# A change to a kernel

A Trainium2 kernel in raw Bass. Each change is traced through the code before it is run; then its result is given, and at the end why.

## The inputs

From the reference program:

~~~python
kernel_name = 'mk_xattn_seq_d2_seqx_r4_7123b8'
~~~

The reference program's inputs, by name, type and shape:

~~~text
x: float32 [8, 112, 512]
ctx_2048: float32 [8, 375, 512]
mask_Bx1xSxS2_ff0: float32 [8, 1, 112, 375]
L0_xattn_Wq: float32 [512, 512]
L0_xattn_bq: float32 [512]
L0_xattn_Wk: float32 [512, 128]
L0_xattn_bk: float32 [128]
L0_xattn_Wv: float32 [512, 128]
L0_xattn_bv: float32 [128]
L0_xattn_Wo: float32 [512, 512]
L0_xattn_bo: float32 [512]
L0_xattn_gamma: float32 [512]
L0_xattn_beta: float32 [512]
L1_xattn_ln1_scale: float32 [512]
L1_xattn_ln1_offset: float32 [512]
L1_xattn_wq1: float32 [512, 2048]
L1_xattn_bq1: float32 [2048]
L1_xattn_wk1: float32 [512, 2048]
L1_xattn_bk1: float32 [2048]
L1_xattn_wv1: float32 [512, 2048]
L1_xattn_bv1: float32 [2048]
L1_xattn_wo1: float32 [2048, 512]
L1_xattn_bo1: float32 [512]
L1_xattn_bias_k1: float32 [1, 1, 16, 128]
L1_xattn_bias_v1: float32 [1, 1, 16, 128]
L1_xattn_ln2_scale: float32 [512]
L1_xattn_ln2_offset: float32 [512]
L1_xattn_wq2: float32 [512, 2048]
L1_xattn_bq2: float32 [2048]
L1_xattn_wk2: float32 [512, 2048]
L1_xattn_bk2: float32 [2048]
L1_xattn_wv2: float32 [512, 2048]
L1_xattn_bv2: float32 [2048]
L1_xattn_wo2: float32 [2048, 512]
L1_xattn_bo2: float32 [512]
L1_xattn_bias_k2: float32 [1, 1, 16, 128]
L1_xattn_bias_v2: float32 [1, 1, 16, 128]
L1_xattn_ln_mlp_scale: float32 [512]
L1_xattn_ln_mlp_offset: float32 [512]
L1_xattn_w_fc1: float32 [512, 2048]
L1_xattn_b_fc1: float32 [2048]
L1_xattn_w_fc2: float32 [2048, 512]
L1_xattn_b_fc2: float32 [512]
~~~

## The kernel

This version passes the check below. Parts that the changes do not touch are left out, as marked.

~~~python
from contextlib import ExitStack
import concourse.bass as bass
from concourse import mybir
F32 = mybir.dt.float32
F32R = mybir.dt.float32r
ALU = mybir.AluOpType
ACT = mybir.ActivationFunctionType
AX_X = mybir.AxisListType.X
P = 128
B, L, S, D = 8, 112, 375, 512
HALVES = 2
HB = B // HALVES
T = HB * L
DC = D // P
SC = 3
KC = S // SC
SK = S + 1
NH0, HD0 = 32, 16
C0 = 4
HPC = NH0 // C0
KV2 = 2
ATT = 2
NH1, HD1 = 16, 128
G1 = 4
HPG = NH1 // G1
# ... lines 26 to 30 left out
PJ, SCR, TP = 3, 2, 2
PJ_C = HB * SC
PJ_CU = 15
PJ_W0 = PJ_C + C0 * PJ_CU
PJ_A = PJ_W0 + 6
PJ_GU = HPG + HB * (HPG + SC) + HB
PJ_AU = 6 + G1 * PJ_GU
PJ_M = PJ_A + ATT * PJ_AU
# ... lines 39 to 45 stand in the diff
MID_M = MID_A + ATT * MID_AU
MID_H = MID_M + HB + MLPG * HPG
K_UNIT = (1, 10, 11, 12)
PLACED = 2
SC_CU, SC_GU = HB * HPC, HB * HPG
SC_A = C0 * SC_CU
SC_H = SC_A + ATT * G1 * SC_GU
TP_CU = HB * HPC + HB
TP_A = C0 * TP_CU
TP_H = TP_A + ATT * G1 * SC_GU
O_A = C0 * HB
O_H = O_A + ATT * G1 * HB
WQ_H = C0 + ATT * G1 + MLPG
WK_H = C0 + ATT * G1
# ... lines 60 to 63 left out
RAW_W0 = RAW_C + 2 * C0
# ... lines 65 to 68 left out
assert PJ_H % PJ == 0 and PJ_A % PJ == 0 and PJ_GU % PJ == 0 and PJ_MU % PJ == 0
assert RAW_C % 2 == 0 and RAW_W0 % 2 == 0
PRM_LN = ATT * G1 * 16
PRM_B1 = PRM_LN + 3 * 8
# ... lines 73 to 82 stand in the diff
    bv_lo_dram = nc.dram_tensor("bv_lo_scratch", (ATT * G1, GW), F32, kind="Internal").ap()
    with ExitStack() as ctx:
        def sb(name, shape, dt=F32):
            return ctx.enter_context(nc.sbuf_tensor(name, shape, dt))
        def sem(name):
            return ctx.enter_context(nc.semaphore(name))
        ctx_hi = sb("ctx_hi", [P, DC, HB, SK], F32R)
        ctx_lo = sb("ctx_lo", [P, DC, HB, SK], F32R)
        h_hi = sb("h_hi", [P, DC, T], F32R)
        h_lo = sb("h_lo", [P, DC, T], F32R)
        qo_hi = sb("qo_hi", [P, 2 * HPG, T], F32R)
        qo_lo = sb("qo_lo", [P, 2 * HPG, T], F32R)
        k_hi = sb("k_hi", [P, HPG, SK], F32R)
        k_lo = sb("k_lo", [P, HPG, SK], F32R)
        v_hi = sb("v_hi", [P, SC * GW], F32R)
        v_lo = sb("v_lo", [P, SC * GW], F32R)
        probs = sb("probs", [P, HPG, 384])
        pt_hi = sb("pt_hi", [P, HPG, SC * L], F32R)
        pt_lo = sb("pt_lo", [P, HPG, SC * L], F32R)
# ... lines 102 to 106 left out
        o_nat = sb("o_nat", [P, HPC, HD0])
        prm = sb("prm", [P, PRM_N])
        cur = sb("cur", [P, 16])
        ln_cur = sb("ln_cur", [P, 8])
        neg_max = sb("neg_max", [P, HPC])
        row_sum = sb("row_sum", [P, 2, HPC])
        inv_sum = sb("inv_sum", [P, HPC])
# ... lines 114 to 118 left out
        probs_flat = probs[:].rearrange("p h n -> p (h n)")
        tmp = [probs_flat[:, 512 * i:512 * i + 512] for i in range(3)]
        xa = xacc[:].rearrange("p (b n) -> p b n", b=HB)
        mask_v = xacc[0:L, 0:HB * S].rearrange("p (b n) -> p b n", b=HB)
        q0_f32 = xacc[:, 1536:1536 + T]
# ... lines 124 to 129 stand in the diff
            "p (n k e) -> p n k e", k=KV2, e=2 * HD0)
        wv_flat = [w["v"][:].rearrange("p c n -> p (c n)") for w in (w_hi, w_lo)]
        ot0 = [w[:, 0:C0 * T].rearrange("p (c t) -> p c t", c=C0) for w in wv_flat]
        flat = {n: [w[n][:].rearrange("p c n -> p (c n)") for w in (w_hi, w_lo)] for n in "qkvo"}
        pj = [ctx.enter_context(nc.psum_tensor(f"pj{i}", [P, 512], F32)) for i in range(PJ)]
# ... lines 135 to 140 stand in the diff
        o_ready, o_mid, o_free = sem("o_ready"), sem("o_mid"), sem("o_free")
        max_ready, exp_ready = sem("max_ready"), sem("exp_ready")
        inv_ready, norm_ready = sem("inv_ready"), sem("norm_ready")
        raw_ready = [sem("raw_ready0"), sem("raw_ready1")]
# ... lines 145 to 150 left out
        q0_ready, v0c_ready, kbias_hi = sem("q0_ready"), sem("v0c_ready"), sem("kbias_hi")
        o_sum, o_inv, o_nat_ready = sem("o_sum"), sem("o_inv"), sem("o_nat_ready")
# ... lines 153 to 163 left out
        def _(sp):
# ... lines 165 to 167 left out
            def load(half_use, n, src, shape):
                slot = n % 2
                dst = raw[:, slot, 0:shape[0] * shape[1]]
                if shape[0] > 1:
                    dst = dst.rearrange("p (c n) -> p c n", c=shape[0])
# ... lines 173 to 277 left out
        def _(pe):
# ... lines 279 to 283 left out
            def transpose(dst, src, parts):
                return nc.tensor.transpose(dst, src, ident[0:parts, 0:parts])
            def q_stage(base, use, unit, width=GW):
                for h in range(width // P):
                    pe.wait_ge(pj_free, base + unit + h + 1)
                    for c in range(DC):
# ... lines 290 to 293 left out
                        last = three(pj[(unit + h) % PJ][:, 0:T], lhs,
                                     (h_hi[:, c, :], h_lo[:, c, :]), c == 0, c == DC - 1)
                    last.then_inc(pj_ready, 1)
            def out_stage(base, use, unit, src, ready, pad=1):
                for b in range(HB):
                    ready(b)
                    pe.wait_ge(pj_free, base + unit + b + 1)
                    for h in range(HPG):
                        if b == 0:
                            pe.wait_ge(w_ready["o"], use * DC + h + 1)
                        last = three(pj[(unit + b) % PJ][0:L, :],
# ... lines 305 to 307 left out
            def ln_stage(base, unit, nl):
                for b in range(HB):
                    pe.wait_ge(xn_ready, nl * HB + b + 1)
                    pe.wait_ge(pj_free, base + unit + b + 1)
                    for c in range(DC):
                        last = transpose(pj[(unit + b) % PJ][:, c * L:(c + 1) * L],
                                         tmp[0][0:L, c * P:(c + 1) * P], L)
                    last.then_inc(pj_ready, 3 if b == HB - 1 else 1)
            pe.wait_ge(setup_dve, 1)
            with pe.Fori(0, HALVES) as hf:
                pjb = hf * PJ_H
                for b in range(HB):
                    pe.wait_ge(ctx_ready, hf * (HB * DC) + (b + 1) * DC)
                    for s in range(SC):
                        unit = b * SC + s
                        pe.wait_ge(pj_free, pjb + unit + 1)
                        if unit == 0:
                            pe.wait_ge(w_ready["v"], hf * WV_H * DC + DC)
                        for c in range(DC):
                            last = three(pj[unit % PJ][0:KC, 0:P],
                                         [t[:, c, b, s * KC:(s + 1) * KC] for t in (ctx_hi, ctx_lo)],
                                         [f[:, c * P:(c + 1) * P] for f in flat["v"]],
                                         c == 0, c == DC - 1)
                        last.then_inc(pj_ready, 1)
                pe.wait_ge(tok_ready, hf * DC + DC)
                pe.sem_inc(pe_passed, 1)
                with pe.Fori(0, C0) as c8:
                    cpj = pjb + c8 * PJ_CU + PJ_C
                    csc = hf * SC_H + c8 * SC_CU
# ... lines 337 to 351 stand in the diff
                            if j == 0:
                                pe.wait_ge(pj_free, cpj + 1 + PJ)
                            pe.wait_ge(pj_free, cpj + unit + 1)
                            for e in range(2):
# ... lines 356 to 413 stand in the diff
                        pe.wait_ge(tp_free, hf * TP_H + TP_A + TP)
                out_stage(pjb + PJ_W0, hf * WO_H, 0, ot0, ready0, pad=3)
                with pe.Fori(0, ATT) as a:
                    apj = pjb + a * PJ_AU + PJ_A
                    ln_stage(apj, 0, hf * NL + a)
                    pe.wait_ge(pj_free, apj + 6 + PJ)
                    pe.sem_inc(pe_passed, 1)
                    with pe.Fori(0, G1) as g:
                        ag = a * G1 + g
                        gpj = apj + g * PJ_GU + 6
                        gsc = hf * SC_H + ag * SC_GU + SC_A
                        gtp = hf * TP_H + ag * SC_GU + TP_A
                        go = hf * O_H + ag * HB + O_A
                        use_k, use_v = hf * WK_H + ag + C0, hf * WV_H + ag + 1
                        def keys1(b, h):
                            unit = HPG + b * (HPG + SC) + h
                            pe.wait_ge(pj_free, gpj + unit + 1)
                            for c in range(DC):
                                if b == 0 and h == 0:
                                    pe.wait_ge(w_ready["k"], use_k * DC + c + 1)
                                last = three(pj[unit % PJ][:, 0:SK],
# ... lines 435 to 438 left out
                        def values1(b, s):
                            unit = HPG + b * (HPG + SC) + HPG + s
                            pe.wait_ge(pj_free, gpj + unit + 1)
                            for c in range(DC):
                                if b == 0 and s == 0:
                                    pe.wait_ge(w_ready["v"], use_v * DC + c + 1)
                                last = three(pj[unit % PJ][0:KC, :],
# ... lines 446 to 448 left out
                            last.then_inc(pj_ready, 1)
                        def scores1(b, h):
                            n = b * HPG + h
                            if h == 0:
                                pe.wait_ge(pj_free, gpj + HPG + b * (HPG + SC) + HPG + PJ)
                            pe.wait_ge(exp_ready, gsc + n + 1)
                            three(scores[n % SCR][0:L, 0:SK],
                                  [q[:, h, b * L:(b + 1) * L] for q in (qo_hi, qo_lo)],
                                  (k_hi[:, h, :], k_lo[:, h, :]), True, True).then_inc(sc_ready, 1)
                        def transpose1(b, h):
                            n = b * HPG + h
                            pe.wait_ge(norm_ready, (hf * ATT * G1 + ag) * SC_GU + n + 1)
                            pe.wait_ge(tp_free, gtp + n + 1)
                            for s in range(SC):
                                last = transpose(tp[n % TP][0:KC + 1, s * L:(s + 1) * L],
                                                 probs[0:L, h, s * KC:(s + 1) * KC + 1], L)
                            last.then_inc(tp_ready, 1)
                        def weigh1(b):
# ... lines 467 to 473 stand in the diff
                                    n = KC + 1 if s == SC - 1 else KC
                                    last = three(o_ps[:, h * L:(h + 1) * L],
                                                 [v[0:n, s, h * P:(h + 1) * P] for v in v1],
                                                 [q[0:n, h, s * L:(s + 1) * L] for q in (pt_hi, pt_lo)],
                                                 s == 0, s == SC - 1)
                            last.then_inc(o_ready, 1)
                        q_stage(gpj, hf * WQ_H + ag + C0, 0)
# ... lines 481 to 497 left out
                            scores1(b, 3)
                            values1(b, 2)
                        for h in range(HPG):
# ... lines 501 to 507 stand in the diff
                pe.wait_ge(pj_free, pjb + PJ_M + 6 + PJ)
                pe.sem_inc(pe_passed, 1)
                with pe.Fori(0, MLPG) as m:
                    mpj = pjb + m * PJ_MU + (PJ_M + 6)
                    q_stage(mpj, hf * WQ_H + m + (C0 + ATT * G1), 0)
                    def ready2(b):
                        if b == 0:
                            pe.wait_ge(pj_free, mpj + HPG + PJ)
                    out_stage(mpj, hf * WO_H + m + (1 + ATT * G1), HPG,
                              [q[:, 0:HPG, :] for q in (qo_hi, qo_lo)], ready2, pad=2)
        @block.scalar
        def _(act):
            def move(dst, src, ready, n, bias=None, mid=None):
                act.wait_ge(ready, n)
                if bias is None:
                    i = nc.scalar.activation(dst, src, ACT.Copy)
                else:
                    i = nc.scalar.activation(dst, src, ACT.Identity, bias=bias)
                if mid is not None:
                    i.then_inc(mid, 1)
            def ln_std(nn, which):
                act.wait_ge(ln_chain, nn * 9 + 8)
                nc.scalar.activation(std[0:L, :], mean_var[0:L, :, 1], ACT.Sqrt,
                                     bias=eps[0:L, which:which + 1]).then_inc(std_ready, 1)
            def ln_stage(nl):
                for b in range(HB):
                    act.wait_ge(ln_t, (nl * HB + b + 1) * 4)
                    nc.scalar.activation(h_hi[:, :, b * L:(b + 1) * L],
                                         tmp[1][:, 0:T].rearrange("p (c l) -> p c l", c=DC),
                                         ACT.Copy).then_inc(pj_mid, 1)
            act.wait_ge(setup_bv, 3)
            act.dma_start(bv_hi_dram, pt_hi[:].rearrange("p h n -> p (h n)")[0:8, 0:GW].bitcast(F32)).then_inc(setup_dma, 16)
            act.dma_start(bv_lo_dram, pt_lo[:].rearrange("p h n -> p (h n)")[0:8, 0:GW].bitcast(F32)).then_inc(setup_dma, 16)
            act.wait_ge(setup_dma, 80)
            act.sem_inc(out_done, 16)
            act.wait_ge(setup_pool, 2)
            for s in w_free.values():
                act.sem_inc(s, 1)
            with act.Fori(0, HALVES) as hf:
                pjb = hf * PJ_H
                act.wait_ge(out_done, hf * 16 + 16)
                act.dma_start(mask_v, mask[bass.ds(hf * HB, HB), :, :].rearrange("b p n -> p b n")).then_inc(mask_in, 16)
                for b in range(HB):
                    for s in range(SC):
                        unit = b * SC + s
                        move(v0[0][0:KC, unit, :], pj[unit % PJ][0:KC, 0:P], pj_ready, pjb + unit + 1,
                             mid=pj_mid)
                with act.Fori(0, C0) as c8:
                    cpj = pjb + c8 * PJ_CU + PJ_C
                    csc = hf * SC_H + c8 * SC_CU
                    ctp = hf * TP_H + c8 * TP_CU
# ... lines 559 to 568 stand in the diff
                        nc.scalar.activation(probs[0:L, h, 0:S], probs[0:L, h, 0:S], ACT.Exp,
                                             bias=neg_max[0:L, j:j + 1], scale=-1.0,
# ... lines 571 to 606 stand in the diff
                act.dma_start(probs_flat[0:L, :], rows_in[0:1, 0:3 * D].partition_broadcast(L)).then_inc(rows_ready, 16)
                ln_std(hf * 4, 0)
                with act.Fori(0, ATT) as a:
                    apj = pjb + a * PJ_AU + PJ_A
                    act.wait_ge(post_ln, hf * 12 + 12)
                    act.dma_start(tmp[2][0:L, :], rows_in[0:1, bass.ds((a + 3) * D, D)].partition_broadcast(L)).then_inc(rows_ready, 16)
                    ln_std(hf * 4 + a + 1, 1)
                    ln_stage(hf * NL + a)
                    with act.Fori(0, G1) as g:
                        ag = a * G1 + g
                        gpj = apj + g * PJ_GU + 6
                        gsc = hf * SC_H + ag * SC_GU + SC_A
                        gtp = hf * TP_H + ag * SC_GU + TP_A
                        go = hf * O_H + ag * HB + O_A
                        gg = hf * ATT * G1 + ag
                        def values1(b, s):
                            unit = HPG + b * (HPG + SC) + HPG + s
                            move(v1[0][0:KC, s, :], pj[unit % PJ][0:KC, :], pj_ready, gpj + unit + 1,
                                 mid=pj_mid)
                            if b == HB - 1 and s == SC - 1:
                                act.sem_inc(w_free["v"], 1)
                        def keys1(b, h):
                            unit = HPG + b * (HPG + SC) + h
                            move(k_hi[:, h, 0:S], pj[unit % PJ][:, 0:S], pj_ready, gpj + unit + 1,
                                 bias=cur[:, 4 + h:5 + h], mid=pj_mid)
                            if b == HB - 1 and h == HPG - 1:
                                act.sem_inc(w_free["k"], 1)
                        def exps1(b, h):
                            n = b * HPG + h
                            act.wait_ge(max_ready, gsc + n + 1 + SCR)
                            nc.scalar.activation(probs[0:L, h, 0:SK], scores[n % SCR][0:L, 0:SK], ACT.Exp,
                                                 bias=neg_max[0:L, h:h + 1],
# ... lines 639 to 643 left out
                        def out1(b):
                            act.wait_ge(o_ready, go + b + 1)
                            for h in range(HPG):
                                i = nc.scalar.activation(qo_hi[:, HPG + h, b * L:(b + 1) * L],
                                                         o_ps[:, h * L:(h + 1) * L], ACT.Identity,
                                                         bias=cur[:, 12 + h:13 + h])
# ... lines 650 to 698 left out
        def _(dve):
            def lo_of(dst, src, hi, mid, n, signal, k=1, bias=None):
                dve.wait_ge(mid, n)
                if bias is None:
                    i = nc.vector.tensor_tensor(dst, src, hi.bitcast(F32), ALU.subtract)
                else:
                    i = nc.vector.scalar_tensor_tensor(dst, src, bias, hi.bitcast(F32), ALU.add, ALU.subtract)
                i.then_inc(signal, k)
# ... lines 707 to 716 left out
            def ln_stage(base, unit, nn, nl, mid0, par):
# ... lines 718 to 727 left out
                for b in range(HB):
# ... lines 729 to 731 left out
                    for c in range(DC):
                        nc.vector.tensor_scalar(tmp[1][:, c * L:(c + 1) * L], bank[:, c * L:(c + 1) * L],
                                                ln_cur[:, c:c + 1], ln_cur[:, 4 + c:5 + c],
                                                ALU.mult, ALU.add).then_inc(ln_t, 1)
                    if b + 1 < HB:
                        normed(b + 1)
                    lo_of(h_lo[:, :, b * L:(b + 1) * L], tmp[1][:, 0:T].rearrange("p (c l) -> p c l", c=DC),
                          h_hi[:, :, b * L:(b + 1) * L], pj_mid, mid0 + b + 1, pj_free,
                          3 if b == HB - 1 else 1)
            def out_stage(base, unit, pad=1):
                for b in range(HB):
                    dve.wait_ge(pj_ready, base + unit + b + 1)
                    if b == HB - 1:
                        dve.sem_inc(w_free["o"], 1)
                    nc.vector.tensor_tensor(xa[0:L, b, :], pj[(unit + b) % PJ][0:L, :], xa[0:L, b, :],
                                            ALU.add).then_inc(pj_free, pad if b == HB - 1 else 1)
            def q_stage(base, mid0, done0):
                for h in range(HPG):
                    dve.wait_ge(pj_mid, mid0 + h + 1)
                    nc.vector.tensor_copy(qo_hi[:, h, :], tmp[h % 3][:, 0:T]).then_inc(qh_done, 1)
                    lo_of(qo_lo[:, h, :], tmp[h % 3][:, 0:T], qo_hi[:, h, :], qh_done, done0 + h + 1, pj_free)
            dve.wait_ge(setup_pool, 2)
            dve.sem_inc(pj_free, PJ)
# ... lines 755 to 761 stand in the diff
            q0 = prm[:, PRM_C:PRM_N].rearrange("p (c e) -> p c e", e=3)[:, :, 0]
            nc.vector.tensor_scalar(q0, q0, SCALE0, None, ALU.mult).then_inc(setup_dve, 1)
            rows8 = xa[0:ATT * G1, :, :]
            nc.vector.tensor_tensor(rows8[:, 2, :], rows8[:, 0, :], rows8[:, 1, :], ALU.subtract).then_inc(setup_bv, 1)
            dve.wait_ge(setup_bv, 1)
            row_hi = pt_hi[:].rearrange("p h n -> p (h n)")[0:8, 0:GW]
            row_lo = pt_lo[:].rearrange("p h n -> p (h n)")[0:8, 0:GW]
            nc.vector.tensor_copy(row_hi, rows8[:, 2, :]).then_inc(setup_bv, 1)
            dve.wait_ge(setup_bv, 2)
            nc.vector.tensor_tensor(row_lo, rows8[:, 2, :], row_hi.bitcast(F32), ALU.subtract).then_inc(setup_bv, 1)
            dve.wait_ge(setup_dve, 2)
            with dve.Fori(0, HALVES) as hf:
                pjb = hf * PJ_H
                midb = hf * MID_H
                dve.wait_ge(pj_free, pjb + PJ)
                nc.vector.memset(place_sel.bitcast(F32), 0.0).then_inc(sel_zero, 1)
                dve.wait_ge(sel_zero, hf + 1)
                for kv in range(KV2):
                    heads = ident[:, kv * 64:kv * 64 + 64].rearrange("p (j d) -> p j d", d=HD0)
                    for e in range(2):
                        for r in range(2):
                            at = 64 * kv + 32 * r + 16 * e
                            nc.vector.tensor_copy(place_sel[:, e, 4 * kv:4 * kv + 4, at:at + HD0], heads)
                for b in range(HB):
                    for s in range(SC):
                        unit = b * SC + s
                        lo_of(v0[1][0:KC, unit, :], pj[unit % PJ][0:KC, 0:P], v0[0][0:KC, unit, :],
                              pj_mid, midb + unit + 1, pj_free)
                with dve.Fori(0, C0) as c8:
                    cpj = pjb + c8 * PJ_CU + PJ_C
                    cmid = midb + c8 * MID_CU + MID_C
                    csc = hf * SC_H + c8 * SC_CU
                    ctp = hf * TP_H + c8 * TP_CU
                    co = hf * O_H + c8 * HB
# ... lines 796 to 820 stand in the diff
                        lo_of(dst[1], tp[n % TP][:, 0:L], dst[0], tp_mid, ctp + n + 1, tp_free,
                              bias=cur[:, 2:3])
                    dve.wait_ge(pj_ready, cpj + 1)
                    dve.wait_ge(pj_free, cpj + PJ)
                    dve.wait_ge(tp_free, ctp + TP)
                    nc.vector.tensor_copy(cur[:, 0:3], prm[:, bass.ds(c8 * 3 + PRM_C, 3)]).then_inc(cur_ready, 1)
                    dve.wait_ge(q0_ready, cc + 1)
                    nc.vector.tensor_copy(q0_split[0], q0_f32).then_inc(q0_hi, 1)
# ... lines 829 to 867 stand in the diff
                for b in range(HB):
                    nc.vector.tensor_tensor(xa[0:L, b, :], xa[0:L, b, :], tmp[0][0:L, :], ALU.add).then_inc(bias_added, 1)
                dve.wait_ge(bias_added, hf * 16 + 4)
                out_stage(pjb + PJ_W0, 0, pad=3)
                dve.sem_inc(w_free["v"], 1)
                dve.wait_ge(pj_free, pjb + PJ_A + PJ)
                ln_stats(hf * 4)
                for b in range(HB):
                    nc.vector.tensor_scalar(xa[0:L, b, :], xa[0:L, b, :], mean_var[0:L, b, 0:1],
                                            rstd[0:L, b:b + 1], ALU.subtract, ALU.mult).then_inc(post_ln, 1)
                for k, op in ((1, ALU.mult), (2, ALU.add)):
# ... lines 879 to 882 left out
                dve.sem_inc(dve_passed, 1)
                with dve.Fori(0, ATT) as a:
                    apj = pjb + a * PJ_AU + PJ_A
                    amid = midb + a * MID_AU + MID_A
                    dve.wait_ge(pj_free, apj + PJ)
                    ln_stage(apj, 0, hf * 4 + a + 1, hf * NL + a, amid,
                             prm[:, bass.ds(a * 8 + PRM_LN, 8)])
                    with dve.Fori(0, G1) as g:
                        ag = a * G1 + g
# ... lines 892 to 895 left out
                        go = hf * O_H + ag * HB + O_A
# ... lines 897 to 901 left out
                        def values1(b, s):
                            unit = HPG + b * (HPG + SC) + HPG + s
                            lo_of(v1[1][0:KC, s, :], pj[unit % PJ][0:KC, :], v1[0][0:KC, s, :], pj_mid,
                                  gmid + unit + 1, pj_free)
                        def max1(b, h):
                            n = b * HPG + h
                            dve.wait_ge(sc_ready, gsc + n + 1)
                            nc.vector.tensor_reduce(neg_max[0:L, h:h + 1], scores[n % SCR][0:L, 0:SK], AX_X,
                                                    ALU.max, negate=True).then_inc(max_ready, 1)
                        def norm1(b, h):
                            n = b * HPG + h
                            dve.wait_ge(exp_ready, gsc + n + 1 + SCR)
                            nc.vector.reciprocal(inv_sum[0:L, h:h + 1], row_sum[0:L, 0, h:h + 1]).then_inc(inv_ready, 1)
                            dve.wait_ge(inv_ready, gg + n + 1)
                            nc.vector.tensor_scalar(probs[0:L, h, 0:SK], probs[0:L, h, 0:SK],
                                                    inv_sum[0:L, h:h + 1], None, ALU.mult).then_inc(norm_ready, 1)
                        def split_p(b, h):
                            n = b * HPG + h
                            lo_of(pt_lo[0:KC + 1, h, :], tp[n % TP][0:KC + 1, 0:SC * L],
                                  pt_hi[0:KC + 1, h, :], tp_mid, gtp + n + 1, tp_free)
                        def out1(b):
                            dve.wait_ge(o_mid, go + b + 1)
                            for h in range(HPG):
                                cols = slice(b * L, (b + 1) * L)
                                i = nc.vector.scalar_tensor_tensor(
                                    qo_lo[:, HPG + h, cols], o_ps[:, h * L:(h + 1) * L], cur[:, 12 + h:13 + h],
# ... lines 928 to 934 stand in the diff
                        nc.vector.tensor_copy(k_hi[:, :, S:SK], kb).then_inc(kbias_hi, 1)
                        dve.wait_ge(kbias_hi, hf * ATT * G1 + ag + 1)
                        nc.vector.tensor_tensor(k_lo[:, :, S:SK], kb, k_hi[:, :, S:SK].bitcast(F32), ALU.subtract)
                        q_stage(gpj, gmid, (hf * (ATT * G1 + MLPG) + ag) * HPG)
# ... lines 939 to 964 left out
                        out_stage(gpj, PJ_GU - HB)
                mlp = pjb + PJ_M
                dve.wait_ge(pj_free, mlp + PJ)
                ln_stage(mlp, 0, hf * 4 + 3, hf * NL + ATT, midb + MID_M, prm[:, PRM_LN + 16:PRM_LN + 24])
# ... lines 969 to 975 stand in the diff
def kernel(**inputs):
    import numpy as np
    import concourse.bacc as bacc
    from concourse.bass_utils import run_bass_kernel_spmd
# ... lines 980 to 982 left out
    def columns(v, n):
        return v.reshape(n, P).T
    def both(name):
        return np.stack([i[f"{L1}{name}1"], i[f"{L1}{name}2"]])
    def rep_kv(a):
        s = a.shape[:-1]
        return np.repeat(a.reshape(*s, 8, 1, HD0), 4, axis=-2).reshape(*s, D)
# ... lines 990 to 996 left out
    rows = np.concatenate([i[L0 + "bo"], i[L0 + "gamma"], i[L0 + "beta"], i[L1 + "bo1"], i[L1 + "bo2"],
# ... lines 998 to 1017 left out
~~~

## The check

Each version is built for the chip and then run in the instruction-level simulator with its race detector on. The run must end, and the outputs must be finite and agree with the reference within bounds. A version can fail by a data race, a semaphore race, a deadlock, NaN or inf, wrong values, a read of memory that it has not written, or a refusal by the build. The simulator fills memory that was never written with NaN and refuses most reads of bytes that still belong to an earlier tile.

## Change 1, to the kernel above

~~~diff
--- before.py
+++ after.py
@@ -39,7 +39,7 @@
 PJ_MU = 9
 PJ_H = PJ_M + 6 + MLPG * PJ_MU
 MID_C = HB * SC
-MID_CU = HB
+MID_CU = HB + HPC // 2
 MID_A = MID_C + C0 * MID_CU
 MID_GU = HPG + HB * (HPG + SC)
 MID_AU = HB + G1 * MID_GU
@@ -73,10 +73,12 @@
 PRM_C = PRM_B1 + 16
 PRM_N = PRM_C + C0 * 3
 NL = ATT + 1
-def tp_unit(u, h):
-    return 4 * u + h + max(0, (u - 1) // 2)
+def tp_unit(n):
+    return n + max(0, (n - 5) // HPC)
 def tp_out_unit(b):
-    return 4 * (2 * b + 3) + b if b < HB - 1 else TP_CU - 1
+    return HPC * b + 13 + b if b < HB - 1 else TP_CU - 1
+def mid_keys(b):
+    return 0 if b == 0 else HPC // 2 + b
 def xattn_program(nc, x, x_t, ctx_t, mask, wq0, wk0, wv0, wo0, wq, wk, wv, wo, w1, w2,
                   bias_v, bv, prm_in, rows_in, out):
     bv_hi_dram = nc.dram_tensor("bv_hi_scratch", (ATT * G1, GW), F32, kind="Internal").ap()
@@ -124,6 +126,7 @@
         q0_split = [qo_lo[:, e, :] for e in range(2)]
         place_sel = qo_lo[:].rearrange("p h n -> p (h n)")[:, 2 * T:2 * T + 2 * HPC * P].rearrange(
             "p (e j m) -> p e j m", e=2, j=HPC)
+        k0 = [k_hi[:, 0, :], k_lo[:, 0, :]]
         v0 = [v[:].rearrange("p (n d) -> p n d", d=P) for v in (v_hi, v_lo)]
         v1 = [v[:].rearrange("p (c n) -> p c n", c=SC) for v in (v_hi, v_lo)]
         v0c = k_hi[:].rearrange("p h n -> p (h n)")[:, SK:SK + 768].rearrange(
@@ -135,6 +138,7 @@
         scores = [ctx.enter_context(nc.psum_tensor(f"scores{i}", [P, 512], F32)) for i in range(SCR)]
         tp = [ctx.enter_context(nc.psum_tensor(f"tp{i}", [P, 512], F32)) for i in range(TP)]
         o_ps = ctx.enter_context(nc.psum_tensor("o_ps", [P, 512], F32))
+        o0 = [o_ps[0:L, 256 * i:256 * i + 256].rearrange("p (h e) -> p h e", e=32) for i in range(2)]
         pj_ready, pj_mid, pj_free = sem("pj_ready"), sem("pj_mid"), sem("pj_free")
         sc_ready = sem("sc_ready")
         tp_ready, tp_mid, tp_free = sem("tp_ready"), sem("tp_mid"), sem("tp_free")
@@ -337,15 +341,17 @@
                     ctp = hf * TP_H + c8 * TP_CU
                     co = hf * O_H + c8 * HB
                     q_stage(cpj, hf * WQ_H + c8, 0, width=P)
-                    def keys0(b):
-                        pe.wait_ge(pj_free, cpj + K_UNIT[b] + 1)
+                    def keys0(b, chunks):
+                        if chunks[0] == 0:
+                            pe.wait_ge(pj_free, cpj + K_UNIT[b] + 1)
                         if b == 0:
                             pe.wait_ge(w_ready["k"], (hf * WK_H + c8) * DC + DC)
-                        for c in range(DC):
+                        for c in chunks:
                             last = three(pj[K_UNIT[b] % PJ][:, 0:SK],
                                          [f[:, c * P:(c + 1) * P] for f in flat["k"]],
                                          (ctx_hi[:, c, b, :], ctx_lo[:, c, b, :]), c == 0, c == DC - 1)
-                        last.then_inc(pj_ready, 3 if b == HB - 1 else 1)
+                        if chunks[-1] == DC - 1:
+                            last.then_inc(pj_ready, 3 if b == HB - 1 else 1)
                     def place(js):
                         for j in js:
                             unit = PLACED + j
@@ -356,58 +362,63 @@
                                 last = nc.tensor.matmul(pj[unit % PJ][:, 0:T], place_sel[:, e, j, :],
                                                         q0_split[e], start=(e == 0), stop=(e == 1))
                             last.then_inc(pj_ready, 1)
-                    def scores0(u, h):
-                        b, j = u // 2, (u % 2) * 4 + h
-                        if u % 2 == 0 and h == 0:
+                    def scores0(n):
+                        b, j = n // HPC, n % HPC
+                        if j == 0:
                             pe.wait_ge(pj_free, cpj + K_UNIT[b] + 1 + PJ)
                         if b == 0:
                             pe.wait_ge(pj_free, cpj + PLACED + j + 1 + PJ)
-                        pe.wait_ge(max_ready, csc + 4 * u + h + 1)
-                        nc.tensor.matmul(scores[h % SCR][0:L, 0:SK], qo_hi[:, j, b * L:(b + 1) * L],
-                                         k_hi[:, 0, :], start=True, stop=True).then_inc(sc_ready, 1)
+                        pe.wait_ge(max_ready, csc + n + 1)
+                        nc.tensor.matmul(scores[n % SCR][0:L, 0:SK], qo_hi[:, j, b * L:(b + 1) * L],
+                                         k0[b % 2], start=True, stop=True).then_inc(sc_ready, 1)
+                    def transpose0(n):
+                        unit = tp_unit(n)
+                        pe.wait_ge(exp_ready, csc + n + 1 + SCR)
+                        pe.wait_ge(tp_free, ctp + unit + 1)
+                        for s in range(SC):
+                            last = transpose(tp[unit % TP][0:KC, s * L:(s + 1) * L],
+                                             probs[0:L, n % 4, s * KC:(s + 1) * KC], L)
+                        last.then_inc(tp_ready, 1)
+                    def weigh0(n):
+                        b, j = n // HPC, n % HPC
+                        at = 256 * (b % 2) + 32 * j
+                        if n == 0:
+                            pe.wait_ge(v0c_ready, (hf * C0 + c8) * 2 + 2)
+                        if j == 0:
+                            pe.wait_ge(o_free, co + b + 1)
+                        pe.wait_ge(tp_free, ctp + tp_unit(n) + 1 + TP)
+                        for s in range(SC):
+                            keys, v = slice(s * L, (s + 1) * L), v0c[0:KC, b * SC + s, j // 4, :]
+                            nc.tensor.matmul(o_ps[0:L, at:at + 32], pt_hi[0:KC, n % 4, keys], v,
+                                             start=(s == 0), stop=False)
+                            last = nc.tensor.matmul(o_ps[0:L, at:at + HD0], pt_lo[0:KC, n % 4, keys],
+                                                    v[:, 0:HD0], start=False, stop=(s == SC - 1))
+                        if j == HPC - 1:
+                            last.then_inc(o_ready, 1)
                     def out_transpose0(b):
                         n = tp_out_unit(b)
                         pe.wait_ge(o_nat_ready, (hf * C0 + c8) * HB + b + 1)
                         pe.wait_ge(tp_free, ctp + n + 1)
                         transpose(tp[n % TP][:, 0:L],
                                   o_nat[0:L, :, :].rearrange("p h d -> p (h d)"), L).then_inc(tp_ready, 1)
-                    keys0(0)
+                    keys0(0, range(DC))
                     place(range(4))
-                    for h in range(4):
-                        scores0(0, h)
-                    place(range(4, 8))
-                    for u in range(2 * HB):
-                        b, hh = u // 2, u % 2
-                        for h in range(4):
-                            n = tp_unit(u, h)
-                            pe.wait_ge(exp_ready, csc + 4 * u + h + 1 + SCR)
-                            pe.wait_ge(tp_free, ctp + n + 1)
-                            for s in range(SC):
-                                last = transpose(tp[n % TP][0:KC, s * L:(s + 1) * L],
-                                                 probs[0:L, h, s * KC:(s + 1) * KC], L)
-                            last.then_inc(tp_ready, 1)
-                            if u + 1 < 2 * HB:
-                                scores0(u + 1, h)
-                        if u % 2 == 0 and u + 2 < 2 * HB:
-                            keys0((u + 2) // 2)
-                        if u % 2 == 0 and u >= 2:
-                            out_transpose0(u // 2 - 1)
-                        if u == 0:
-                            pe.wait_ge(v0c_ready, (hf * C0 + c8) * 2 + 2)
-                        if hh == 0:
-                            pe.wait_ge(o_free, co + b + 1)
-                        for h in range(4):
-                            j = hh * 4 + h
-                            pe.wait_ge(tp_free, ctp + tp_unit(u, h) + 1 + TP)
-                            for s in range(SC):
-                                keys = slice(s * L, (s + 1) * L)
-                                nc.tensor.matmul(o_ps[0:L, 32 * j:32 * j + 32], pt_hi[0:KC, h, keys],
-                                                 v0c[0:KC, b * SC + s, hh, :], start=(s == 0), stop=False)
-                                last = nc.tensor.matmul(o_ps[0:L, 32 * j:32 * j + HD0], pt_lo[0:KC, h, keys],
-                                                        v0c[0:KC, b * SC + s, hh, 0:HD0], start=False,
-                                                        stop=(s == SC - 1))
-                        if hh == 1:
-                            last.then_inc(o_ready, 1)
+                    for n in range(4):
+                        scores0(n)
+                        place([4 + n])
+                    for n in range(SC_CU):
+                        b, j = n // HPC, n % HPC
+                        transpose0(n)
+                        if n + 4 < SC_CU:
+                            scores0(n + 4)
+                        if j < 2 and b + 1 < HB:
+                            keys0(b + 1, (2 * j, 2 * j + 1))
+                        if n >= 2:
+                            weigh0(n - 2)
+                        if n >= 12 and j == 4:
+                            out_transpose0((n - 12) // HPC)
+                    weigh0(SC_CU - 2)
+                    weigh0(SC_CU - 1)
                     out_transpose0(HB - 1)
                 def ready0(b):
                     if b == 0:
@@ -467,7 +478,7 @@
                             if b == 0:
                                 pe.wait_ge(bvrow_in, (hf * ATT * G1 + ag) * 32 + 32)
                             pe.wait_ge(pj_free, gpj + HPG + (b + 1) * (HPG + SC) + PJ)
-                            pe.wait_ge(o_free, go + b + 1)
+                            pe.wait_ge(o_free, go + b + 2)
                             for h in range(HPG):
                                 pe.wait_ge(tp_free, gtp + b * HPG + h + 1 + TP)
                                 for s in range(SC):
@@ -501,7 +512,7 @@
                             transpose1(HB - 1, h)
                         weigh1(HB - 1)
                         def ready1(b):
-                            pe.wait_ge(o_free, go + b + 1 + 1)
+                            pe.wait_ge(o_free, go + b + 1 + 2)
                         out_stage(gpj, hf * WO_H + ag + 1, PJ_GU - HB,
                                   [q[:, HPG:2 * HPG, :] for q in (qo_hi, qo_lo)], ready1)
                 ln_stage(pjb + PJ_M, 0, hf * NL + ATT)
@@ -559,10 +570,13 @@
                     co = hf * O_H + c8 * HB
                     cc = hf * C0 + c8
                     def keys0(b):
-                        move(k_hi[:, 0, :], pj[K_UNIT[b] % PJ][:, 0:SK], pj_ready, cpj + K_UNIT[b] + 1,
+                        move(k0[b % 2], pj[K_UNIT[b] % PJ][:, 0:SK], pj_ready, cpj + K_UNIT[b] + 1,
                              bias=cur[:, 1:2], mid=pj_mid)
                         if b == HB - 1:
                             act.sem_inc(w_free["k"], 1)
+                    def placed(j):
+                        unit = PLACED + j
+                        move(qo_hi[:, j, :], pj[unit % PJ][:, 0:T], pj_ready, cpj + unit + 1, mid=pj_mid)
                     def exps0(n):
                         b, j, h = n // HPC, n % HPC, n % 4
                         act.wait_ge(max_ready, csc + n + 1 + SCR)
@@ -571,36 +585,40 @@
                                              accum_out=row_sum[0:L, b % 2, j:j + 1]).then_inc(exp_ready, 1)
                     def out0(b):
                         n = tp_out_unit(b)
-                        for k, dst in ((0, ot0[0]),):
-                            act.wait_ge(tp_ready, ctp + n + 1)
-                            nc.scalar.activation(dst[:, bass.ds(c8, 1), b * L:(b + 1) * L].rearrange("p c l -> p (c l)"),
-                                                 tp[n % TP][:, 0:L], ACT.Identity,
-                                                 bias=cur[:, 2:3]).then_inc(tp_mid, 1)
+                        act.wait_ge(tp_ready, ctp + n + 1)
+                        nc.scalar.activation(
+                            ot0[0][:, bass.ds(c8, 1), b * L:(b + 1) * L].rearrange("p c l -> p (c l)"),
+                            tp[n % TP][:, 0:L], ACT.Identity, bias=cur[:, 2:3]).then_inc(tp_mid, 1)
+                    def lo_outputs(b):
+                        act.wait_ge(o_ready, co + b + 1)
+                        nc.scalar.activation(o_nat[0:L, :, :], o0[b % 2][:, :, HD0:32],
+                                             ACT.Copy).then_inc(o_mid, 1)
                     act.wait_ge(cur_ready, hf * WQ_H + c8 + 1)
                     act.wait_ge(pj_ready, cpj + 1)
                     act.sem_inc(w_free["q"], 1)
                     nc.scalar.activation(q0_f32, pj[0][:, 0:T], ACT.Identity, bias=cur[:, 0:1],
                                          scale=SCALE0).then_inc(q0_ready, 1)
                     keys0(0)
-                    for n in range(3):
-                        exps0(n)
-                    for u in range(2 * HB):
-                        for h in range(4):
-                            n = tp_unit(u, h)
-                            move(pt_hi[0:KC, h, :], tp[n % TP][0:KC, 0:SC * L], tp_ready, ctp + n + 1,
-                                 mid=tp_mid)
-                            if 4 * u + h + 3 < SC_CU:
-                                exps0(4 * u + h + 3)
-                        if u % 2 == 0 and u + 2 < 2 * HB:
-                            keys0((u + 2) // 2)
-                        if u % 2 == 0 and u >= 2:
-                            out0(u // 2 - 1)
-                        if u % 2 == 1:
-                            b = u // 2
-                            act.wait_ge(o_ready, co + b + 1)
-                            nc.scalar.activation(o_nat[0:L, :, :],
-                                                 o_ps[0:L, 0:256].rearrange("p (h e) -> p h e", e=32)[:, :, HD0:32],
-                                                 ACT.Copy).then_inc(o_mid, 1)
+                    placed(1)
+                    placed(3)
+                    exps0(0)
+                    placed(5)
+                    exps0(1)
+                    placed(7)
+                    exps0(2)
+                    for n in range(SC_CU):
+                        b, j, unit = n // HPC, n % HPC, tp_unit(n)
+                        move(pt_hi[0:KC, n % 4, :], tp[unit % TP][0:KC, 0:SC * L], tp_ready, ctp + unit + 1,
+                             mid=tp_mid)
+                        if n >= 10 and j == 2:
+                            lo_outputs((n - 10) // HPC)
+                        if n + 3 < SC_CU:
+                            exps0(n + 3)
+                        if j == 1 and b + 1 < HB:
+                            keys0(b + 1)
+                        if n >= 12 and j == 4:
+                            out0((n - 12) // HPC)
+                    lo_outputs(HB - 1)
                     out0(HB - 1)
                 act.wait_ge(max_ready, hf * SC_H + SC_A + SCR)
                 act.dma_start(xa[0:L, :, :], x[bass.ds(hf * T, T), :].rearrange("(b p) n -> p b n", p=L)).then_inc(x_in, 16)
@@ -755,7 +773,7 @@
             dve.sem_inc(max_ready, SCR)
             dve.sem_inc(exp_ready, SCR)
             dve.sem_inc(tp_free, TP)
-            dve.sem_inc(o_free, 1)
+            dve.sem_inc(o_free, 2)
             dve.wait_ge(setup_dma, 48)
             q1 = prm[:, 0:PRM_LN].rearrange("p (j e) -> p j e", e=16)[:, :, 0:HPG]
             nc.vector.tensor_scalar(q1, q1, SCALE1, None, ALU.mult).then_inc(setup_dve, 1)
@@ -796,25 +814,40 @@
                     cc = hf * C0 + c8
                     ob = hf * (C0 * HB) + c8 * HB
                     def keys0(b):
-                        dve.wait_ge(pj_mid, cmid + b + 1)
+                        dve.wait_ge(pj_mid, cmid + mid_keys(b) + 1)
                         for r in (32, 96):
                             rows = slice(r, r + 32)
                             i = nc.vector.scalar_tensor_tensor(
-                                k_hi[rows, 0, :], pj[K_UNIT[b] % PJ][rows, 0:SK], cur[rows, 1:2],
-                                k_hi[rows, 0, :].bitcast(F32), ALU.add, ALU.subtract)
+                                k0[b % 2][rows, :], pj[K_UNIT[b] % PJ][rows, 0:SK], cur[rows, 1:2],
+                                k0[b % 2][rows, :].bitcast(F32), ALU.add, ALU.subtract)
                         i.then_inc(pj_free, 3 if b == HB - 1 else 1)
-                    def placed(js):
-                        for j in js:
-                            unit = PLACED + j
+                    def placed(j):
+                        unit = PLACED + j
+                        if j % 2 == 1:
+                            dve.wait_ge(pj_mid, cmid + 1 + j // 2 + 1)
+                            dve.wait_ge(pj_free, cpj + unit + PJ)
+                            dve.sem_inc(pj_free, 1)
+                        else:
                             dve.wait_ge(pj_ready, cpj + unit + 1)
                             nc.vector.tensor_copy(qo_hi[:, j, :], pj[unit % PJ][:, 0:T]).then_inc(pj_free, 1)
-                    def max0(u, h):
-                        b, j = u // 2, (u % 2) * 4 + h
-                        dve.wait_ge(sc_ready, csc + 4 * u + h + 1)
+                    def max0(n):
+                        b, j = n // HPC, n % HPC
+                        dve.wait_ge(sc_ready, csc + n + 1)
                         dve.sem_inc(dve_passed, 1)
                         nc.vector.tensor_tensor_reduce(
-                            probs[0:L, h, 0:S], scores[h % SCR][0:L, 0:S], mask_v[:, b, :], -1.0, 3.0e38,
+                            probs[0:L, n % 4, 0:S], scores[n % SCR][0:L, 0:S], mask_v[:, b, :], -1.0, 3.0e38,
                             ALU.add, ALU.min, neg_max[0:L, j:j + 1]).then_inc(max_ready, 1)
+                    def outputs(b):
+                        dve.wait_ge(exp_ready, csc + HPC * (b + 1) + SCR)
+                        nc.vector.reciprocal(inv_sum[0:L, :], row_sum[0:L, b % 2, :]).then_inc(o_inv, 1)
+                        dve.wait_ge(o_mid, co + b + 1)
+                        nc.vector.tensor_tensor(o_nat[0:L], o0[b % 2][:, :, 0:HD0], o_nat[0:L],
+                                                ALU.add).then_inc(o_free, 1)
+                        dve.wait_ge(o_inv, ob + b + 1)
+                        dve.wait_ge(o_free, co + b + 3)
+                        nc.vector.tensor_tensor(o_nat[0:L], o_nat[0:L],
+                                                inv_sum[0:L, :].unsqueeze(2).broadcast_to([L, HPC, HD0]),
+                                                ALU.mult).then_inc(o_nat_ready, 1)
                     def out0(b):
                         n = tp_out_unit(b)
                         dst = [o[:, bass.ds(c8, 1), b * L:(b + 1) * L].rearrange("p c l -> p (c l)") for o in ot0]
@@ -829,39 +862,30 @@
                     lo_of(q0_split[1], q0_f32, q0_split[0], q0_hi, cc + 1, pj_free)
                     dve.wait_ge(cur_ready, hf * WQ_H + c8 + 1)
                     keys0(0)
-                    placed(range(4))
+                    for j in range(4):
+                        placed(j)
                     dve.wait_ge(mask_in, hf * 16 + 16)
-                    for h in range(4):
-                        max0(0, h)
-                    placed(range(4, 8))
+                    for n in range(4):
+                        max0(n)
+                        placed(4 + n)
                     for e, v in enumerate(v0):
                         nc.vector.tensor_copy(
                             v0c[0:KC, :, :, e * HD0:(e + 1) * HD0],
                             v[0:KC, :, bass.ds(c8 * (KV2 * HD0), KV2 * HD0)].bitcast(F32).rearrange(
                                 "p n (k d) -> p n k d", d=HD0)).then_inc(v0c_ready, 1)
-                    for u in range(2 * HB):
-                        b = u // 2
-                        for h in range(4):
-                            n = tp_unit(u, h)
-                            if u + 1 < 2 * HB:
-                                max0(u + 1, h)
-                            lo_of(pt_lo[0:KC, h, :], tp[n % TP][0:KC, 0:SC * L], pt_hi[0:KC, h, :],
-                                  tp_mid, ctp + n + 1, tp_free)
-                        if u % 2 == 0 and u + 2 < 2 * HB:
-                            keys0((u + 2) // 2)
-                        if u % 2 == 0 and u >= 2:
-                            out0(u // 2 - 1)
-                        if u % 2 == 1:
-                            dve.wait_ge(exp_ready, csc + 4 * u + 4 + SCR)
-                            nc.vector.reciprocal(inv_sum[0:L, :], row_sum[0:L, b % 2, :]).then_inc(o_inv, 1)
-                            dve.wait_ge(o_mid, co + b + 1)
-                            o_hi = o_ps[0:L, 0:256].rearrange("p (h e) -> p h e", e=32)[:, :, 0:HD0]
-                            nc.vector.tensor_tensor(o_nat[0:L], o_hi, o_nat[0:L], ALU.add).then_inc(o_free, 1)
-                            dve.wait_ge(o_inv, ob + b + 1)
-                            dve.wait_ge(o_free, co + b + 2)
-                            nc.vector.tensor_tensor(o_nat[0:L], o_nat[0:L],
-                                                    inv_sum[0:L, :].unsqueeze(2).broadcast_to([L, HPC, HD0]),
-                                                    ALU.mult).then_inc(o_nat_ready, 1)
+                    for n in range(SC_CU):
+                        b, j, unit = n // HPC, n % HPC, tp_unit(n)
+                        if n + 4 < SC_CU:
+                            max0(n + 4)
+                        lo_of(pt_lo[0:KC, n % 4, :], tp[unit % TP][0:KC, 0:SC * L], pt_hi[0:KC, n % 4, :],
+                              tp_mid, ctp + unit + 1, tp_free)
+                        if j == 1 and b + 1 < HB:
+                            keys0(b + 1)
+                        if n >= 10 and j == 2:
+                            outputs((n - 10) // HPC)
+                        if n >= 12 and j == 4:
+                            out0((n - 12) // HPC)
+                    outputs(HB - 1)
                     out0(HB - 1)
                 dve.wait_ge(x_in, hf * 16 + 16)
                 dve.wait_ge(rows_ready, hf * 64 + 16)
@@ -928,7 +952,7 @@
                                     qo_hi[:, HPG + h, cols].bitcast(F32), ALU.add, ALU.subtract)
                             i.then_inc(o_free, 1)
                         dve.wait_ge(pj_ready, gpj + 1)
-                        dve.wait_ge(o_free, go + 1)
+                        dve.wait_ge(o_free, go + 2)
                         nc.vector.tensor_copy(cur[:], prm[:, bass.ds(ag * 16, 16)]).then_inc(cur_ready, 1)
                         dve.wait_ge(cur_ready, hf * WQ_H + ag + C0 + 1)
                         kb = cur[:, 8:12].unsqueeze(2)
@@ -969,7 +993,7 @@
                 with dve.Fori(0, MLPG) as m:
                     mpj = pjb + m * PJ_MU + (PJ_M + 6)
                     dve.wait_ge(pj_ready, mpj + 1)
-                    dve.wait_ge(o_free, hf * O_H + O_H + 1)
+                    dve.wait_ge(o_free, hf * O_H + O_H + 2)
                     nc.vector.tensor_copy(cur[:, 0:HPG], prm[:, bass.ds(m * HPG + PRM_B1, HPG)]).then_inc(cur_ready, 1)
                     q_stage(mpj, midb + m * HPG + (MID_M + HB), (hf * (ATT * G1 + MLPG) + m + ATT * G1) * HPG)
                     out_stage(mpj, HPG, pad=2)
~~~

### Trace

1. Hunks, with HPC = 8, HB = 4, SC_CU = 32, TP_CU = 36.
- `MID_CU` 4 to 8: ScalarE now posts four more `pj_mid` per chunk.
- `tp_unit(n)`, `tp_out_unit(b)` and `mid_keys(b)` renumber `tp` and `pj_mid` units.
- `k0`: keys alternate between `k_hi[:, 0, :]` and `k_lo[:, 0, :]`.
- `o0`: two 256-column halves of the one-bank `o_ps`.
- PE chunk loop: split `keys0`, new `scores0`, `transpose0`, `weigh0`, loop over n.
- PE `weigh1`, `ready1`: `o_free` thresholds +1.
- ScalarE: `k0`, `placed` for odd j, `lo_outputs`, new loop.
- VectorE: `o_free` seed 2, `placed`, `max0`, `outputs`, new loop, two later `o_free` thresholds +1.

2. `tp` numbering. `tp_unit`: n = 0..12 gives 0..12, n = 13 gives 14, n = 20 gives 21, n = 21 gives 23, n = 28 gives 30, n = 29 gives 32, n = 31 gives 34. `tp_out_unit` gives 13, 22, 31, 35. All three engines emit the output unit after n = 12, 20, 28 and after the loop. The order is 0..35 without gap on each engine, and 36 equals TP_CU.

3. `pj_mid` count. ScalarE posts in order: keys0(0) = 1, placed 1, 3, 5, 7 = 2..5, keys0(1..3) = 6, 7, 8. VectorE waits `cmid + mid_keys(b) + 1` = 1, 6, 7, 8 and `cmid + 1 + j // 2 + 1` = 2, 3, 4, 5. These match, and 8 is MID_CU.

4. `pj_free` in `placed`. For odd j, VectorE first waits `cpj + unit + PJ`, the value reached once unit − 1 has been freed by its own `tensor_copy`, then does `sem_inc(pj_free, 1)`. For j = 1: unit 3, wait cpj + 6, after frees of units 0, 1, 2 on a base of cpj + 3. The increments therefore stay in unit order. The ScalarE copy is complete because `pj_mid` is attached to it. Per chunk: 1 + 1 + 8 + 1 + 1 + 3 = 15 = PJ_CU.

5. Does the opening deadlock? PE: q, keys0(0), place 0..3, scores0(0), place 4, and so on. scores0(0) needs `pj_free` ≥ cpj + 6, met by placed(0). Place 4 (unit 6) needs cpj + 7, met by placed(1). scores0(2) needs `max_ready` csc + 3, which max0(0) gives after scores0(0). ScalarE placed(5) needs PE place 5, which follows scores0(1); exps0(0) before it needs only max0(0). VectorE placed(5) follows max0(1). scores0(3) needs max0(1) and placed(3). No cycle forms.

6. Keys. keys0(b+1) is split over j = 0 and j = 1 in bank `K_UNIT % 3` = 1, 2, 0; the instructions between the halves write `scores`, `tp` and `o_ps`, so the group's bits survive. scores0(8) is issued at n = 4 and waits `pj_free` cpj + 14, given by VectorE keys0(1) at its n = 1. Overwrite of `k0[0]` by batch 2: ScalarE waits `pj_ready` of unit 11, attached to PE's matmul at n = 9, and the last reader scores0(7) was issued at n = 3. The Trainium skill, "PSUM — Partial Sum Buffer", states that matmuls start and complete in program order, so that increment covers the reader. `v0c` starts at column SK of `k_hi`, clear of both key buffers.

7. `probs` and `pt` slots. max0(n+4) writes `probs[n % 4]` after `sc_ready` of scores0(n+4), which PE issues after transpose0(n). ScalarE rewrites `pt_hi[n % 4]` after `tp_ready` of transpose0(n); weigh0(n−4) was issued at iteration n − 2, earlier on PE. weigh0(n) waits `tp_free` ≥ ctp + unit + 1 + TP, the `lo_of` of its own unit. All three are closed by those waits.

8. `o_free` counting. Seed 2, one increment per `outputs(b)`. weigh0 at j = 0 waits `co + b + 1`. In chunk 0: batch 0 needs 1, batch 1 needs 2, both met by the seed; batch 2 needs 3, the add of outputs(0), which frees half 0. By address the double buffer is right. The later thresholds all moved by +1 with the seed, and `co + b + 3` in `outputs` is that batch's own add.

9. Are the two halves independent in hardware? `o_ps` is `[P, 512]` fp32, 2048 bytes per partition, one bank. `o0[0]` is columns 0..255 and `o0[1]` columns 256..511, both on partitions 0..111, so the same four quadrants. Batch 0: weigh0(7) is issued at n = 9 and increments `o_ready` to co + 1. ScalarE `lo_outputs(0)` at its n = 10 waits `o_ready` co + 1 and reads `o0[0][:, :, HD0:32]`; VectorE `outputs(0)` then waits `o_mid` and reads `o0[0][:, :, 0:HD0]`. PE at n = 10 runs weigh0(8), writing `o_ps[0:L, 256:288]` with `start=True`. Its waits are `o_free` ≥ co + 2, already met by the seed in chunk 0, and `tp_free` of unit 8, which VectorE posts at its n = 8.

10. Is weigh0(8) ordered with the ScalarE read by another path? ScalarE reaches `lo_outputs(0)` after `move` waited on `tp_ready` of transpose0(10), which PE issues before weigh0(8) in the same iteration, so weigh0(8) is not known complete. Conversely, what PE waits on before weigh0(8) is `exp_ready` of exp 10 (ScalarE's n = 7), `max_ready` of max0(12) and `tp_free` of unit 8 (VectorE's n = 8); all precede `lo_outputs(0)`. Neither direction is ordered. weigh0(9) at n = 11 is the same: it needs exp 11, max0(13) and unit 9, from ScalarE's n = 8 and VectorE's n = 9. Both engines are released by transpose0(10) at almost the same moment. The Trainium skill, "PSUM — Partial Sum Buffer", states that two engines on one bank and quadrant collide even at disjoint columns, and that PSUM must be guarded by bank rather than by address. The old code waited `o_free` co + b + 1 on a seed of 1, which held PE off the whole bank until the add finished; the seed of 2 removes that guard.

11. Written-bits. `start=(s == 0)` clears the bank's bits, but every earlier head's group is closed by then and its data stay, so values are unaffected.

12. Remaining places. `o_nat` is rewritten by `lo_outputs(1)` after `o_ready` from weigh0(15) at n = 17, later on PE than out_transpose0(0) at n = 12. `row_sum[b % 2]` is rewritten by exp 16, behind max0(16) at VectorE's n = 12, issued after the multiply that waited `o_inv` and after `lo_of` at n = 11. ScalarE writing `qo_hi` from PSUM has legal operands.

13. Weighing. Counts balance and no cycle was found. The one fault is structural: TensorE writes to half 1 of the `o_ps` bank are unordered with the ScalarE and VectorE reads of half 0, first in chunk 0 at n = 10, and again for each batch. The bytes are disjoint, so a detector working purely by address would let it through; one that guards banks reports a PSUM bank conflict. The forecast is a data race.

Verdict before the run: it fails with a data race (chance of passing: 20 in 100).

### Result

The version failed with a data race.

~~~text
PsumBankConflict: PSUM bank conflict (core 0): Activation READ(o_ps) and the earlier PE WRITE(o_ps) both use PSUM bank 7, partitions 0-31, and nothing orders them: the earlier instruction is PE instruction #320 and engine Activation is only synchronized with PE instructions through #303.
Prior Instruction I-1906 :  PE Matmult out=[dt.float32@o_ps_set+288:[[512, 112], [1, 16]]] in=[dt.float32r@k_hi_set+696:[[1504, 125], [1, 16]], dt.float32r@pt_lo_set+560:[[1344, 125], [1, 112]]] start_tensor_calc=False stop_tensor_calc=True tile_size=(128, 128) tile_position=(0, 0) 
Current Instruction I-4021 : ACT Activation wait:S[o_ready]>=R[Activation_tmp_4018] out=[dt.float32@o_nat_set:[[128, 112], [1, 128]]] in=[dt.float32@o_ps_set+16:[[512, 112], [32, 8], [1, 16]], 0, 1, 0] func=ActivationFunctionType.Copy  update:S[o_mid]++1
~~~

## Trying a fix

Steps 9 and 10 found this fault: the write at `o_ps`+288 is `weigh0(9)` in half 1, the unordered Activation read at +16 is `lo_outputs(0)` in half 0. With all 8 banks allocated, `weigh0` must wait for the previous batch's add, `co + b + 2`, as `weigh1` does.

~~~diff
--- before.py
+++ after.py
@@ -386,5 +386,5 @@
                             pe.wait_ge(v0c_ready, (hf * C0 + c8) * 2 + 2)
                         if j == 0:
-                            pe.wait_ge(o_free, co + b + 1)
+                            pe.wait_ge(o_free, co + b + 2)
                         pe.wait_ge(tp_free, ctp + tp_unit(n) + 1 + TP)
                         for s in range(SC):
~~~

The add of `outputs(b - 1)` follows ScalarE's read through `o_mid`, so one wait keeps TensorE off the bank during both reads, across chunks too. The risk is a cycle: at n = 10 `weigh0(8)` now waits for `outputs(0)`. That needs `weigh0(7)`, `scores0(14)` and `transpose0(10)`, all issued earlier. Batches 2 and 3 repeat this at n = 18 and 26. The totals are unchanged. A fault in the left-out lines or the new interleaving remains possible. Chance of passing: 85 in 100.

The patched version passed the check.

The run confirms that `co + b + 2` orders the reported pair and that the new wait closes no cycle; the patched version was not run on a chip. The patch cures the fault. It gives up the overlap of one batch's reads with the next batch's `weigh0`, so alternating halves no longer buys any. PE now waits in order at n = 10, before `transpose0(11)`. Issuing `weigh0(8)` one iteration later would not replace the wait, since step 10 shows that PE's other waits at n = 11 do not order it either.

## Why change 1 failed

The deciding rule is in the Trainium skill, "PSUM — Partial Sum Buffer": two engines must be ordered per bank and quadrant, even at disjoint columns. That page reports an error status and wrong read data on trn2, so the version can go wrong on a chip too, whenever the two accesses overlap in time. Before the change, a seed of 1 with the wait `co + b + 1` kept PE off the bank until the add finished.

The trace in hindsight. Steps 9 and 10 decided it, and both hold.

One phrase of step 13 is false: "again for each batch" holds for the reads of batches 0 to 2 only. For the last batch of a chunk, PE's `out_transpose0(HB - 1)` waits `o_nat_ready`, which follows both reads, before any later write to `o_ps`.

The result settles the doubt in step 13: the detector guards banks, not only addresses. The VectorE read of half 0 that step 13 also named was not reported. The patched version orders it as well, since the add that makes it posts `o_free`.

To carry over. When a change double-buffers a PSUM tensor by column halves and raises the seed of its free semaphore, check whether both halves lie in one 2 KiB bank on the same quadrants. If they do, TensorE's writes to one half must still be ordered, before or after, with every ScalarE or VectorE access to the other.
